# A change to a kernel

A Trainium2 kernel in raw Bass. Each change is traced through the code before it is run; then its result is given, and at the end why.

## The inputs

From the reference program:

~~~python
kernel_name = 'mk_perceiver_d2_seqx_r8_e2c65c'
~~~

The reference program's inputs, by name, type and shape:

~~~text
x: float32 [4, 128, 128]
ctx_1024: float32 [4, 2048, 128]
L0_xattn_Wq: float32 [128, 128]
L0_xattn_bq: float32 [128]
L0_xattn_Wk: float32 [128, 128]
L0_xattn_bk: float32 [128]
L0_xattn_Wv: float32 [128, 128]
L0_xattn_bv: float32 [128]
L0_xattn_Wo: float32 [128, 128]
L0_xattn_bo: float32 [128]
L0_attn_W_in: float32 [128, 512]
L0_attn_conv_w: float32 [256, 1, 4]
L0_attn_conv_b: float32 [256]
L0_attn_W_x: float32 [256, 40]
L0_attn_W_dt: float32 [8, 256]
L0_attn_b_dt: float32 [256]
L0_attn_A_log: float32 [256, 16]
L0_attn_D: float32 [256]
L0_attn_W_out: float32 [256, 128]
L0_ffn_w_gate: float32 [512, 128]
L0_ffn_w_up: float32 [512, 128]
L0_ffn_w_down: float32 [128, 512]
L1_xattn_Wg: float32 [128, 128]
L1_xattn_bg: float32 [128]
L1_xattn_Wo: float32 [128, 128]
L1_xattn_bo: float32 [128]
L1_attn_w_qkv: float32 [384, 128]
L1_attn_w_proj: float32 [128, 128]
L1_attn_b_proj: float32 [128]
L1_attn_rel_bias_table: float32 [32, 16]
L1_ffn_W1: float32 [512, 128]
L1_ffn_b1: float32 [512]
L1_ffn_W2: float32 [128, 512]
L1_ffn_b2: float32 [128]
~~~

## The kernel

This version passes the check below. Parts that the changes do not touch are left out, as marked.

~~~python
from contextlib import ExitStack
import concourse.bass as bass
from concourse import mybir
ALU = mybir.AluOpType
ACT = mybir.ActivationFunctionType
F32 = mybir.dt.float32
BF16 = mybir.dt.bfloat16
AX = mybir.AxisListType.X
P = 128
NB = 4
D = 128
T = NB * P
NH, HD = 16, 8
HG = 4
NG = NH // HG
KEYS = 2048
NC = KEYS // P
# ... lines 18 to 20 left out
CONV = 4
# ... lines 22 to 24 left out
NBUCKET = 32
# ... lines 26 to 31 left out
BC = 2 * NS
DBC = 3 * BC + DTR
EARLY = [("x", T), ("ident", P), ("wqT", D), ("wkT", D), ("wvT", D)]
COLS = [("bq", 1), ("bk", 1), ("bv", 1), ("head_mask", HG), ("conv_b", DH), ("b_dt", DH), ("d_skip", DH),
        ("a_log", DH * NS), ("b1", IC), ("bg", 1), ("one_hot", BC), ("woT", D), ("head_rows", D)]
LATE = [("w_in", 4 * P), ("w_x", DH * DBC), ("w_dt", DH * P), ("w_out", DH * D), ("w_gateT", INNER),
# ... lines 38 to 53 stand in the diff
    at, out = 0, {}
    for name, width in fields:
        out[name] = (at, at + width)
        at += width
    return out, at
def two_layers(nc, early, cols, late, rows, ctx_T, taps, ctx, out):
    st = ExitStack()
    with st:
# ... lines 62 to 74 left out
        def C(name, i=0, n=1):
            return cols_sb[:, co[name][0] + i:co[name][0] + i + n]
        def L(name):
            return late_sb[:, la[name][0]:la[name][1]]
        def row(name):
            return rows_sb[:, ROWS.index(name), :]
        ident = E("ident")
        ctx_T_sb = sb("ctx_T_sb", [P, NB, NC, P])
# ... lines 83 to 92 left out
        rstd = sb("rstd", [P, NB])
# ... lines 94 to 100 left out
        v_T = sb("v_T", [P, P])
# ... lines 102 to 105 left out
        sum_ones = sb("sum_ones", [P, HG, HG, HD])
        inv_T = sb("inv_T", [P, P])
        attn_T = sb("attn_T", [P, 2, P])
        region = sb("region", [P, REGION])
        used = {}
        def turn(branch, shape, dt=F32, at=None):
# ... lines 112 to 115 left out
            at = used.get(branch, 0) if at is None else at
# ... lines 117 to 129 left out
        bc_parts = sb("bc_parts", [3 * BC, T], BF16)
# ... lines 131 to 134 left out
        w_tap = turn("ssm", [CONV, DH * P])
# ... lines 136 to 151 left out
        w_tmp = sb("w_tmp", [P, INNER])
# ... lines 153 to 184 left out
        sums = sb("sums", [P, NB])
# ... lines 186 to 203 left out
        bank = [st.enter_context(nc.psum_tensor(f"bank{i}", [P, 512], F32)) for i in range(8)]
# ... lines 205 to 212 left out
        def heads_bank(v):
            return bank[7 if v >= NB and v % 2 else 5]
        def late_proj(b):
            return bank[b - 2][:, 0:P]
        def by_act(w):
            return w % NG in COPIED_BY_ACT[w // (4 * NB)]
        def copies(w):
            n = sum(by_act(i) for i in range(w))
            return {"turned_act": n, "turned_dve": w - n}
        def copied(w):
            name = "turned_act" if by_act(w) else "turned_dve"
            return S[name], copies(w + 1)[name]
        def turned_xn(n, b):
            at = bank[[4 if b % 2 else 7, 6, 5 + b % 2, 7 if b == 3 else b][n]]
# ... lines 227 to 240 stand in the diff
            fin ext ext_ps ext_row rng z_inv z_out xnT_all xq8 hid_ps hid_sb h_round h_clip h_q h_q_last down8""".split()
        S = {n: sem("s_" + n) for n in names}
        ctx_T_in = [sem(f"s_ctx_T_in{b}") for b in range(NB)]
        ctx_T_rest_in = sem("s_ctx_T_rest_in")
        ctx_in = [sem(f"s_ctx_in{b}") for b in range(NB)]
        def done(ins, name):
            return ins.then_inc(S[name], 1)
        block = st.enter_context(nc.Block())
# ... lines 249 to 257 stand in the diff
                          rows.partition_broadcast(P)).then_inc(S["rows_in"], 16)
            sp_.dma_start(late_sb[:, :], late).then_inc(S["late_in"], 16)
            sp_.dma_start(w_tap[:, :, :].rearrange("p j c -> p (j c)"), taps.partition_broadcast(P)).then_inc(S["taps_in"], 16)
            for b in range(NB):
                sp_.dma_start(ctx_sb[:, b, :, :], ctx[b].rearrange("(p r) d -> p r d", r=NC)).then_inc(ctx_in[b], 16)
            sp_.wait_ge(S["bias_sb"], 1)
            sp_.wait_ge(S["state"], 2)
            skewed = bass.AP(bias_dram, 0, [[P * (REL + 2), NH], [REL + 2, P], [1, REL]])
            sp_.dma_start(skewed, bias_vec[:, None, 0:REL].to_broadcast([NH, P, REL])).then_inc(S["bias_out"], 16)
            sp_.wait_ge(S["bias_out"], 16)
            sp_.wait_ge(S["x_ready"], 3 * NB)
            by_query = bass.AP(bias_dram, P - 1, [[REL + 1, P], [P * (REL + 2), NH], [1, P]])
            sp_.dma_start(rel_bias[:, :, :], by_query).then_inc(S["bias_in"], 16)
            for b in (0, 2):
                sp_.wait_ge(S["x_ready"], 5 * NB + b + 1)
                sp_.dma_start(out[b], X[6][:, b, :]).then_inc(S["stored"], 16)
            sp_.wait_ge(S["stored"], 16 * NB)
        @block.gpsimd
        def _(pool):
            steps = [0]
            def link(ins):
                done(ins, "pool_step")
                steps[0] += 1
                pool.wait_ge(S["pool_step"], steps[0])
# ... lines 282 to 286 left out
            pool.wait_ge(S["early_in"], 16)
# ... lines 288 to 291 left out
            def add_bias(i, name):
# ... lines 293 to 295 left out
                else:
                    pool.wait_ge(S["early_in"], 16)
# ... lines 298 to 342 left out
        def _(act):
            steps = [0]
            def link(ins):
                done(ins, "act_step")
                steps[0] += 1
                act.wait_ge(S["act_step"], steps[0])
            def rsqrt_var(i, b):
                act.wait_ge(S["ln_mv"], NB * i + b + 1)
                link(act.activation(lnv[:, b:b + 1], mv[:, b, 1:2], ACT.Ln, bias=eps_col[:, :]))
                done(act.activation(rstd[:, b:b + 1], lnv[:, b:b + 1], ACT.Exp, scale=-0.5), "ln_rstd")
            def copy_xn_T(n, b):
                act.wait_ge(S["xnT"], NB * n + b + 1)
                dst = xn_pad[:, b, CONV - 1:] if n == 1 else xn_T[:, b * P:b * P + P]
                if n == 1:
                    act.wait_ge(S["pads"], 2)
                done(act.activation(dst, turned_xn(n, b), ACT.Copy), "xnT_sb")
            def keys(v):
                act.wait_ge(S["kv_ps"], 2 * v + 2 if v else 1)
                done(act.activation(k_T[:, v * P:v * P + P], bank[6][:, 0:P], ACT.Identity, bias=C("bk")), "k_sb")
            def values(v):
# ... lines 363 to 369 stand in the diff
                for hf in range(DH):
                    shared = conv_at[0][0] == conv_at[1][0]
                    act.wait_ge(S["conv_ps"], DH * i + (DH if shared else hf + 1))
                    at, col = conv_at[hf]
                    done(act.activation(u[:, hf, b0 * P:b1 * P], bank[at][:, col:col + n], ACT.Silu,
                                        bias=C("conv_b", hf)), "u")
            def gates(i):
                b0, b1, _, (gate_bank, at) = SSM_GROUPS[i]
                n = (b1 - b0) * P
                act.wait_ge(S["gates_ps"], i + 1)
# ... lines 380 to 386 left out
            def copy_probs(w):
                act.wait_ge(S["probs_T_ps"], w + 1)
                if w // NG >= 2:
                    act.wait_ge(S["sums_ps"], w // NG - 1)
                done(act.activation(probs_T[:, w % (2 * NG)].rearrange("p h k -> p (h k)"), turned_bank(w)[:, :],
                                    ACT.Copy), "turned_act")
            def exponentials(w):
                own = probs[:, w % 4].rearrange("p h k -> p (h k)")
                if w >= 4 * NB:
                    act.wait_ge(S["less_pool"], w - 4 * NB + 1)
                    done(act.activation(own, own, ACT.Exp), "probs")
                elif w % NG >= LESS_BY_DVE:
                    act.wait_ge(S["less_dve"], (NG - LESS_BY_DVE) * (w // NG) + w % NG - LESS_BY_DVE + 1)
                    done(act.activation(own, own, ACT.Exp), "probs")
                else:
# ... lines 402 to 404 left out
                    for j in range(HG):
                        ins = act.activation(probs[:, w % 4, j, :], bank[w % NG][:, j * P:j * P + P], ACT.Exp,
                                             bias=neg_max[:, w % 4, j:j + 1])
# ... lines 408 to 441 stand in the diff
                done(act.activation(ident_b[:, :], ident, ACT.Copy), "consts")
                done(act.activation(ident_255[:, :], ident[0:2 * IC, 0:2 * IC], ACT.Copy, scale=INV255), "consts")
            def rates():
                a_rates = a_neg[:, :, :].rearrange("p a n -> p (a n)")
                link(act.activation(a_rates, C("a_log", 0, DH * NS), ACT.Exp))
                done(act.activation(a_rates, a_rates, ACT.Copy, scale=-1.0), "a_neg")
            act.preload_act_table_set("natural_log_exp_and_others")
            act.wait_ge(S["early_in"], 16)
            act.wait_ge(S["eps_set"], 1)
            rsqrt_var(0, 0)
            rsqrt_var(0, 1)
            copy_xn_T(0, 0)
            rsqrt_var(0, 2)
            copy_xn_T(0, 1)
            rsqrt_var(0, 3)
            act.wait_ge(S["cols_in"], 16)
# ... lines 458 to 464 stand in the diff
            gates(1)
            channel_inputs(2)
            gates(2)
            for hf in range(DH):
                done(act.activation(skip[:, hf, :], ident, ACT.Copy, scale=C("d_skip", hf)), "skip")
            act.wait_ge(S["dbc_ps"], 1)
            done(act.activation(dt_low[96:96 + DTR, :], bank[6][96:96 + DTR, :], ACT.Copy), "dt_sb")
            done(act.activation(bc_parts[:, :], bank[6][0:3 * BC, :], ACT.Copy), "bc_hi")
            act.preload_act_table_set("natural_log_exp_and_others")
# ... lines 474 to 524 left out
            for b in range(NB):
                act.wait_ge(S["q_mul"], b // 2 + 1)
                done(act.activation(q_rnd[:, b, :], xn[:, b, :], ACT.Identity, scale=q_mul[:, b:b + 1],
                                    bias=round_col[:, :]), "q_rnd")
# ... lines 529 to 535 left out
            def round_hidden(b):
                act.wait_ge(S["h_mul"], b // 2 + 1)
                done(act.activation(h_rnd[:, b, :], hid[:, b, :], ACT.Identity, scale=h_mul[:, b:b + 1],
                                    bias=round_col[:, :]), "h_rnd")
# ... lines 540 to 581 left out
            for b in range(NB):
                act.wait_ge(S["shift"], b + 1)
                for g in range(4):
# ... lines 585 to 588 left out
                    done(act.activation(p2[:, b % 2, g, :], bank[g][:, :], ACT.Exp, bias=shift[:, b:b + 1],
                                        accum_out=part_sum[:, b, g:g + 1]), "p2")
                if b >= 1:
                    rsqrt_var(4, b - 1)
            copy_mix(NB - 1)
            for b in range(NB - 1):
                copy_xn_T(3, b)
            rsqrt_var(4, NB - 1)
# ... lines 597 to 604 stand in the diff
                act.wait_ge(S["xn"], 5 * NB + b + 1)
                done(act.activation(X[5][:, b, :], late_proj(b), ACT.Copy), "x_ready")
            act.wait_ge(S["z_out"], 1)
            for c in range(IC):
                act.wait_ge(S["hid_ps"], c + 1)
                done(act.activation(h_T[:, c, :], bank[c][:, :], ACT.Gelu, scale=zs[:, 0, 5:6],
                                    bias=C("b1", c)), "hid_sb")
# ... lines 612 to 621 left out
        def _(dve):
            steps = [0]
            def link(ins):
                done(ins, "dve_step")
                steps[0] += 1
                dve.wait_ge(S["dve_step"], steps[0])
# ... lines 628 to 633 left out
            def moments(i, b):
                if i:
                    dve.wait_ge(S["x_ready"], NB * (i - 1) + b + 1)
                link(dve.bn_stats(stats[:, b, :], X[i][:, b, :]))
                done(dve.bn_aggr(mv[:, b, :], stats[:, b, :]), "ln_mv")
            def normed(i, b):
                dve.wait_ge(S["ln_rstd"], NB * i + b + 1)
                done(dve.tensor_scalar(xn[:, b, :], X[i][:, b, :], mv[:, b, 0:1], rstd[:, b:b + 1],
                                       ALU.subtract, ALU.mult), "xn")
            def place_values(b, src):
                own = bass.AP(v_heads, b * HG * NG * HG * HD,
                              [[NB * HG * NG * HG * HD, P], [(NG * HG + 1) * HD, HG], [HG * HD, NG], [1, HD]])
# ... lines 646 to 652 stand in the diff
                                       apply_absolute_value=True), "w_red")
            def weight_sums():
                dve.wait_ge(S["bias_vec"], 1)
                done(dve.tensor_copy(bias_vec[:, :], bank[0][0:NH, 2 * P:4 * P]), "bias_sb")
                link(dve.tensor_reduce(w_pair[:, :], bank[0][0:2, P:2 * P], AX, ALU.max))
                link(dve.tensor_scalar(w_scale[:, 0:3], bank[0][:, 0:3], 1.0 / (INNER * D), 1e-5, ALU.mult, ALU.max))
                done(dve.tensor_scalar(w_diag[:, :], ident[0:2, 0:2], w_pair[:, 0:1], None, ALU.mult), "w_diag")
            def weight_inverses():
                dve.wait_ge(S["w_all"], 1)
                link(dve.tensor_scalar(w_scale[:, 3:5], bank[0][:, 8:10], INV127, 1e-8, ALU.mult, ALU.max))
                done(dve.reciprocal(w_inv[:, :], w_scale[:, :]), "w_scaled")
            def queries(ph, b):
                dve.wait_ge(S["q_ps"], (2 if b else 1) if ph == 0 else 3 + b // (NB - 1))
                dve.wait_ge(S["cols_in"], 16)
                cols = slice(b * P, b * P + P)
                src = bank[7][:, 0:P] if ph and b == NB - 1 else bank[5][:, cols]
                q = src[:, None, :].to_broadcast([P, HG, P])
                mask = C("head_mask", 0, HG)[:, :, None].to_broadcast([P, HG, P])
                if ph == 0:
                    ins = dve.scalar_tensor_tensor(q_heads[:, :, cols], q, C("bq"), mask, ALU.add, ALU.mult)
                else:
                    ins = dve.tensor_tensor(q_heads[:, :, cols], q, mask, ALU.mult)
                done(ins, "q_heads")
            def copy_probs(w):
                dve.wait_ge(S["probs_T_ps"], w + 1)
                if w // NG >= 2:
                    dve.wait_ge(S["sums_ps"], w // NG - 1)
# ... lines 680 to 691 stand in the diff
                    dve.wait_ge(S["probs"], w - 3)
                done(dve.tensor_reduce(neg_max[:, w % 4, :], bank[w % NG][:, :].rearrange("p (h k) -> p h k", h=HG),
                                       AX, ALU.max, negate=True), "neg_max")
            def less_maxima(w):
                dve.wait_ge(S["neg_max"], w + 1)
                if w >= 4:
                    dve.wait_ge(S["probs_T_ps"], w - 3)
                done(dve.tensor_tensor(probs[:, w % 4], bank[w % NG][:, :].rearrange("p (h k) -> p h k", h=HG),
                                       neg_max[:, w % 4, :, None].to_broadcast([P, HG, P]), ALU.add), "less_dve")
            def biased_maxima(w):
                t, g = w % (4 * NB), w % NG
                dve.wait_ge(S["scores"], w // NG + 1)
                dve.wait_ge(S["bias_in"], 16)
                if t >= 4:
                    dve.wait_ge(S["less_pool"], t - 3)
                for j in range(HG):
                    ins = dve.tensor_tensor_reduce(neg_biased[:, t % 4, j, :], bank[g][:, j * P:j * P + P],
                                                   rel_bias[:, HG * g + j, :], -1.0, HIGHEST,
                                                   ALU.add, ALU.min, neg_max[:, w % 4, j:j + 1])
                done(ins, "neg_max")
            def token_extremes(b):
                dve.wait_ge(S["xn"], 5 * NB + b + 1)
                dve.tensor_reduce(ext[:, 0, 0, b:b + 1], xn[:, b, :], AX, ALU.max)
                done(dve.tensor_reduce(ext[:, 0, 1, b:b + 1], xn[:, b, :], AX, ALU.min, negate=True), "ext")
            def project_add(i_out, ph, b):
                v = ph * NB + b
                dve.wait_ge(S["proj"], v + 1)
# ... lines 719 to 770 stand in the diff
                dve.wait_ge(S["ext_ps"], 2 * i + 2)
                link(dve.tensor_reduce(rng[:, i, :], bank[7][:, 256:256 + 2 * IC].rearrange("p (m c) -> p m c", m=2),
                                       AX, ALU.max))
            def affine_step(i):
                z = zs[:, i, :]
                link(dve.tensor_scalar(z[:, 0:1], rng[:, i, 0:1], rng[:, i, 1:2], 1e-8, ALU.add, ALU.max))
                done(dve.reciprocal(z[:, 1:2], z[:, 0:1]), "z_inv")
                dve.wait_ge(S["z_inv"], i + 1)
            def affine_bounds(i, w):
                z = zs[:, i, :]
                at = mark(dve.tensor_scalar(z[:, 7:8], rng[:, i, 1:2], z[:, 1:2], 255.0, ALU.mult, ALU.mult))
# ... lines 782 to 789 left out
            link(dve.memset(neg_round[:, :], -ROUND))
            dve.wait_ge(S["early_in"], 16)
            moments(0, 0)
            moments(0, 1)
            normed(0, 0)
            moments(0, 2)
            normed(0, 1)
            moments(0, 3)
# ... lines 798 to 804 stand in the diff
                done(dve.tensor_copy(bc_parts[0:end, :], bc_rest[0:end, :]), "bc_parts")
                dve.wait_ge(S["bc_parts"], 1 if end > BC else 2)
            for hf in range(DH):
                dve.wait_ge(S["sp_abs"], hf + 1)
                ins = dve.tensor_scalar(du[:, hf, :], bank[4 + hf][:, :], C("b_dt", hf), 0.0, ALU.add, ALU.max)
# ... lines 810 to 826 left out
            for k in range(NS * DH):
# ... lines 828 to 833 left out
                if k // DH in BY_PE:
                    dve.wait_ge(S["drive_pe"], DH * BY_PE.index(k // DH) + k % DH + 1)
# ... lines 836 to 848 left out
            dve.wait_ge(S["gate_sb"], len(SSM_GROUPS))
# ... lines 850 to 856 left out
            def token_steps(src, size, step, inv, mul, pair, ready, between=()):
                cols = slice(2 * pair, 2 * pair + 2)
                between = list(between) + [None] * 3
                at = mark(dve.tensor_reduce(size[:, cols], src[:, cols, :], AX, ALU.max, apply_absolute_value=True))
# ... lines 861 to 863 left out
                at = mark(dve.tensor_scalar(step[:, cols], size[:, cols], 1e-5, None, ALU.max))
# ... lines 865 to 867 left out
                at = mark(dve.reciprocal(inv[:, cols], step[:, cols]))
# ... lines 869 to 885 left out
            def hidden(b):
# ... lines 887 to 933 left out
            for b in range(NB):
# ... lines 935 to 947 left out
                if b >= 1:
                    normed(4, b - 1)
            finish_gated(NB - 1)
# ... lines 951 to 957 stand in the diff
                done(dve.bn_aggr(mv[:, b, :], stats[:, b, :]), "ln_mv")
            def late_normed(b):
                dve.wait_ge(S["ln_rstd"], 5 * NB + b + 1)
                done(dve.tensor_scalar(xn[:, b, :], late_proj(b), mv[:, b, 0:1], rstd[:, b:b + 1],
                                       ALU.subtract, ALU.mult), "xn")
            late_moments(2)
            copy_probs(8 * NB - 1)
# ... lines 965 to 1012 left out
        def _(pe):
            def mm(dst, lhsT, rhs, start=True, stop=True):
                return pe.matmul(dst, lhsT, rhs, start=start, stop=stop)
            def turn_xn(i, n, b):
                pe.wait_ge(S["xn"], NB * i + b + 1)
                if n == 3:
                    pe.wait_ge(S["p2"] if b < 3 else S["x_ready"], 4 * NB)
                elif n == 1:
                    pe.wait_ge(S["v_sb"], NB)
                    if b:
                        pe.wait_ge(S["xnT_sb"], NB * n + b)
                elif b >= 2:
                    pe.wait_ge(S["xnT_sb"], NB * n + b - 1)
                if n == 0 and b == 0:
                    pe.wait_ge(S["wz"], HG)
                done(pe.transpose(turned_xn(n, b), xn[:, b, :], ident), "xnT")
            def keep_warm(n, at):
# ... lines 1030 to 1050 stand in the diff
                pe.wait_ge(S["w_red"], 2)
                pe.wait_ge(S["w_red_act"], 3)
                mm(bank[0][:, 0:3], ones[:, :], w_red[:, 0:3])
                pe.transpose(bank[0][0:2, P:2 * P], w_red[:, 3:5], ident)
                done(mm(bank[0][0:NH, 2 * P:4 * P], L("bias_table")[0:NBUCKET, :], L("bias_hot")[0:NBUCKET, :]), "bias_vec")
            def spread_maxima():
                pe.wait_ge(S["w_diag"], 1)
                done(mm(bank[0][:, 8:10], ones[0:2, :], w_diag[:, :]), "w_all")
            def channels(i, part):
# ... lines 1060 to 1069 left out
                pe.wait_ge(S["w_tap"], CONV)
# ... lines 1071 to 1075 left out
            def self_queries_keys(b0, b1):
# ... lines 1077 to 1079 left out
                if b0:
                    pe.wait_ge(S["v_sb"], 2 * NB)
                    pe.wait_ge(S["q_heads"], 2 * NB - 1)
                    q_at, k_at = bank[7][:, 0:P], bank[5][:, cols]
                done(mm(q_at, L("wqkvT")[:, 0:D], xn_T[:, cols]), "q_ps")
                done(mm(k_at, L("wqkvT")[:, D:2 * D], xn_T[:, cols]), "kv_ps")
            def self_values():
                pe.wait_ge(S["xnT_sb"], 4 * NB)
                for b in range(NB):
                    ins = mm(bank[7][:, b * P:b * P + P], xn_T[:, b * P:b * P + P], L("wqkvT")[:, 2 * D:3 * D])
                done(ins, "v_ps")
# ... lines 1091 to 1098 stand in the diff
                for j in range(HG):
                    ins = pe.transpose(turned_bank(w)[:, j * P:j * P + P], probs[:, w % 4, j, :], ident)
                done(ins, "probs_T_ps")
            def by_heads(v, col, left):
                for j in range(HG):
                    for g in range(NG):
                        ins = mm(heads_bank(v)[32 * g:32 * g + 32, col:col + P], left(j, g),
                                 probs_T[:, (4 * v + g) % (2 * NG), j, :], j == 0, j == HG - 1)
                return ins
            def heads(ph, b):
# ... lines 1109 to 1111 left out
                pe.wait_ge(S["v_sb"], v + 1)
# ... lines 1113 to 1116 left out
                elif b == 0:
                    pe.wait_ge(S["k_sb"], NB + 3)
# ... lines 1119 to 1123 left out
            def head_sums(ph, b):
                pe.wait_ge(S["sum_ones"], HG)
                done(by_heads(ph * NB + b, P, lambda j, g: sum_ones[:, j].rearrange("p k d -> p (k d)")), "sums_ps")
            def scores(ph, b):
                cols = slice(b * P, b * P + P)
                pe.wait_ge(S["k_sb"], b + 1 if ph == 0 else NB + (1, 2, 2, 3)[b])
                pe.wait_ge(S["q_heads"], ph * NB + b + 1)
                if b and ph == 0:
                    pe.wait_ge(S["probs"], NG * (b - 1) + LESS_BY_DVE)
                    pe.wait_ge(S["less_dve"], (NG - LESS_BY_DVE) * b)
                elif b:
                    pe.wait_ge(S["neg_max"], 4 * NB + NG * b)
                for j in range(HG):
                    for g in range(NG):
# ... lines 1138 to 1188 stand in the diff
            pe.wait_ge(S["early_in"], 16)
            pe.wait_ge(S["wz"], HG)
            turn_xn(0, 0, 0)
            turn_xn(0, 0, 1)
# ... lines 1193 to 1199 stand in the diff
                cols = slice(b0 * P, b1 * P)
                for hf in range(DH):
                    pe.wait_ge(S["u"], DH * i + hf + 1)
                    ins = mm(bank[6][0:DBC, cols], L("w_x")[:, hf * DBC:(hf + 1) * DBC], u[:, hf, cols],
                             hf == 0, hf == DH - 1)
            done(ins, "dbc_ps")
# ... lines 1206 to 1209 left out
            pe.wait_ge(S["bc_parts"], 2)
            pe.wait_ge(S["consts"], 2)
            def spread_b(n):
# ... lines 1213 to 1216 left out
                else:
                    pe.wait_ge(S["gate_sb"], len(SSM_GROUPS))
# ... lines 1219 to 1241 left out
            def drive(k):
                n, hf = k // DH, k % DH
                pe.wait_ge(S["du_B"], BY_PE.index(n) + 1)
# ... lines 1245 to 1389 left out
                mix(b, 3)
            for b in range(NB - 1):
# ... lines 1392 to 1398 stand in the diff
                pe.wait_ge(S["neg_max"], 8 * NB)
                mm(late_proj(b), ident, xb[:, b, :], True, False)
                pe.wait_ge(S["attn"], v + 1)
                done(mm(late_proj(b), attn_T[:, v % 2, :], L("w_projT"), False, True), "proj")
            def turn_last_xn(b):
                pe.wait_ge(S["xn"], 5 * NB + b + 1)
                ins = pe.transpose(bank[6][:, b * P:b * P + P], xn[:, b, :], ident)
                if b == NB - 1:
                    done(ins, "xnT_all")
            def extremes(i):
                pe.wait_ge(S["ext"], NB + i)
                done(pe.transpose(bank[7][0:2 * IC, 384:512], ext[:, i, :, :].rearrange("p m c -> p (m c)"), ident),
                     "ext_ps")
# ... lines 1412 to 1419 stand in the diff
            late_project(3)
            for b in range(NB):
# ... lines 1422 to 1440 left out
def buckets():
    import math
    import numpy as np
    half, exact, far = NBUCKET // 2, NBUCKET // 4, 128
# ... lines 1445 to 1455 left out
    def rows_of(m, at=0):
# ... lines 1457 to 1507 left out
~~~

## The check

Each version is built for the chip and then run in the instruction-level simulator with its race detector on. The run must end, and the outputs must be finite and agree with the reference within bounds. A version can fail by a data race, a semaphore race, a deadlock, NaN or inf, wrong values, a read of memory that it has not written, or a refusal by the build. The simulator fills memory that was never written with NaN and refuses most reads of bytes that still belong to an earlier tile.

## Change 1, to the kernel above

~~~diff
--- before.py
+++ after.py
@@ -38,16 +38,17 @@
         ("w_upT", INNER), ("w_downT", INNER), ("w1T", INNER), ("w2T", INNER), ("wgT", D), ("wo1", D),
         ("wqkvT", 3 * D), ("w_projT", D), ("bias_table", NH), ("bias_hot", 2 * P)]
 ROWS = ["bo0", "bo1", "b_proj", "b2"]
-HEADS, SUMS, SCALE, PROJECT, ADD, RSTD, NORM, TURN = 6, 7, 7, 8, 8, 9, 10, 12
-COPIED_BY_ACT = (1, 3), (0, 1, 2)
+STAGES = (dict(heads=6, sums=7, inverse=7, scale=7, project=8, add=9, rstd=10, norm=10, turn=12),
+          dict(heads=5, sums=5, inverse=5, scale=7, project=8, add=8, rstd=9, norm=11))
+COPIED_BY_ACT = (0, 2), (0, 1, 2)
 LESS_BY_DVE = 2
-def due(t, stage):
-    b = (t - stage) // NG
-    return b if (t - stage) % NG == 0 and 0 <= b < NB else None
-STEPS = NG * (NB - 1) + TURN + 1, 4 * NB
+def due(ph, t, stage):
+    at = t - STAGES[ph][stage]
+    return at // NG if at % NG == 0 and 0 <= at // NG < NB else None
+STEPS = NG * (NB - 1) + STAGES[0]["turn"] + 1, 4 * NB
 BY_PE = tuple(range(5, NS, 2))
-CHANNELS = {17: [(0, 0)], 20: [(0, 1)], 21: [(0, "gates"), (1, "gates"), (1, 0), (1, 1)]}
-FILLS = {"early_in": 20, "first_exp": 18, "bc_parts": 16, "hidden": 12, "hidden_rest": 12, "swiglu_out": 4}
+CHANNELS = {19: [(0, 0)], 20: [(0, 1)], 21: [(0, "gates"), (1, "gates"), (1, 0), (1, 1)]}
+FILLS = {"early_in": 22, "ctx_rest": 8, "first_scores": 3, "first_exp": 18, "bc_parts": 16, "hidden": 12, "hidden_rest": 12, "swiglu_out": 4}
 SSM_GROUPS = [(0, 2, [(1, 0), (1, 2 * P)], (0, 0)), (2, 3, [(2, 0), (2, P)], (2, 2 * P)),
               (3, 4, [(3, 0), (5, 0)], (4, 0))]
 def places(fields):
@@ -227,14 +228,10 @@
             return at[:, 3 * P:4 * P] if n == 1 else at[:, b * P:b * P + P]
         def turned_xq(b):
             return bank[0 if b % 2 else 7][:, 0:P // 2].bitcast(BF16)
-        def kv_bank(v, i):
-            return bank[4 if v == 0 and i == 1 else 6]
-        def v_tok_at(v):
-            return bank[6 if v else 4][:, 2 * P:3 * P]
         names = """taps_in early_in cols_in late_in rows_in bias_out bias_in stored consts ones_set eps_set act_step dve_step
             pool_step w_red w_diag w_all w_scaled w_quant bias_vec bias_sb ln_mv ln_rstd xn xnT xnT_sb x_ready
             xb_ready q_ps q_heads wz kv_ps k_sb vT_sb v_tok_ps v_ps v_sb scores neg_max probs probs_T_ps
-            turned_act turned_dve less_dve less_pool sum_ones sums_ps attn proj gates_ps conv_ps w_tap u gate_sb dbc_ps
+            turned_act turned_dve less_dve less_pool sum_ones sums_ps inv_sum attn proj gates_ps conv_ps w_tap u gate_sb dbc_ps
             bc_hi bc_parts dt_sb dt_ps sp_abs sp_exp dt_base delta delta_rest du du_rest read_last skip a_neg pads w_red_act b_ps c_ps c_sb
             decay drive drive_pe b_tok_ps b_tok duT duT_sb du_B state read y y2 out_ps q_mul q_rnd h_mul h_rnd xq q_gate xqT xqT_sb gate_ps up_ps silu
             hid hq hqT hqT_sb down g_ps g_sb g_scores c_gate_ps c_gate row_max shift p2 p2T p2T_sb mix mix_sb
@@ -249,9 +246,9 @@
         @block.sync
         def _(sp_):
             sp_.dma_start(early_sb[:, :], early).then_inc(S["early_in"], 16)
-            for half, here in ((slice(0, NC // 2), ctx_T_in[0]), (slice(NC // 2, NC), ctx_T_rest_in)):
-                sp_.dma_start(ctx_T_sb[:, 0, half, :], ctx_T[0][:, half, :]).then_inc(here, 16)
+            sp_.dma_start(ctx_T_sb[:, 0, 0:NC // 2, :], ctx_T[0][:, 0:NC // 2, :]).then_inc(ctx_T_in[0], 16)
             sp_.dma_start(cols_sb[:, :], cols).then_inc(S["cols_in"], 16)
+            sp_.dma_start(ctx_T_sb[:, 0, NC // 2:NC, :], ctx_T[0][:, NC // 2:NC, :]).then_inc(ctx_T_rest_in, 16)
             for b in range(1, NB):
                 sp_.dma_start(ctx_T_sb[:, b, :, :], ctx_T[b]).then_inc(ctx_T_in[b], 16)
             sp_.dma_start(rows_sb[:, :, :].rearrange("p r d -> p (r d)"),
@@ -363,7 +360,7 @@
                 act.wait_ge(S["kv_ps"], 2 * v + 2)
                 if v:
                     act.wait_ge(S["v_tok_ps"], v)
-                done(act.activation(v_T[:, :], kv_bank(v, 1)[:, P:2 * P], ACT.Identity, bias=C("bv")), "vT_sb")
+                done(act.activation(v_T[:, :], bank[6][:, P:2 * P], ACT.Identity, bias=C("bv")), "vT_sb")
             def channel_inputs(i):
                 b0, b1, conv_at, _ = SSM_GROUPS[i]
                 n = (b1 - b0) * P
@@ -408,34 +405,52 @@
                     done(ins, "probs")
             def sum_weights(i):
                 act.wait_ge(S["late_in"], 16)
+                if i:
+                    act.wait_ge(S["w_red_act"], i)
                 done(act.activation(w_tmp[:, :], L(w_names[i]), ACT.Abs, accum_out=w_red[:, i:i + 1]), "w_red_act")
-            def attention(ph):
-                for t in range(STEPS[ph]):
-                    w = ph * 16 + t
-                    if ph == 0 and t % NG == 0 and 1 <= t <= 4 * NB:
+            def inverse(v):
+                act.wait_ge(S["sums_ps"], v + 1)
+                if v:
+                    act.wait_ge(S["attn"], v)
+                link(act.activation(inv_T[:, :], heads_bank(v)[:, P:2 * P], ACT.Ln))
+                done(act.activation(inv_T[:, :], inv_T[:, :], ACT.Exp, scale=-1.0), "inv_sum")
+            def first_attention():
+                for t in range(STEPS[0]):
+                    b, g = t // NG, t % NG
+                    if g == 2 and b < NB:
+                        copy_probs(t - 2)
+                    if b < NB:
+                        exponentials(t)
+                    if t == 1:
+                        values(0)
+                    if t == 3 or g == 1 and 0 < b < NB - 1:
+                        keys(b + 1)
+                        values(b + 1)
+                    if g == 3 and b < NB:
+                        copy_probs(t - 1)
+                    if t in (2, 6, 10):
+                        (constants, rates, lambda: sum_weights(0))[b]()
+                    if t in (13, 14):
+                        sum_weights(t - 12)
+                    if due(0, t, "inverse") is not None:
+                        inverse(due(0, t, "inverse"))
+                    if due(0, t, "rstd") is not None:
+                        rsqrt_var(1, due(0, t, "rstd"))
+                        if due(0, t, "rstd") == NB - 1:
+                            act.preload_act_table_set("silu_and_others")
+                    if due(0, t, "turn") is not None:
+                        copy_xn_T(1, due(0, t, "turn"))
+            def second_attention():
+                for t in range(STEPS[1]):
+                    w = 4 * NB + t
+                    exponentials(w)
+                    if due(1, t, "inverse") is not None:
+                        inverse(NB + due(1, t, "inverse"))
+                    if t >= 1 and by_act(w - 1):
                         copy_probs(w - 1)
-                    if t < 4 * NB:
-                        exponentials(w)
-                    if ph == 0 and t == 0:
-                        values(0)
-                    if ph == 0 and t % NG == 1 and t // NG + 1 < NB:
-                        keys(t // NG + 1)
-                        values(t // NG + 1)
-                    if ph == 0 and t % NG == 3 and t < 4 * NB:
-                        copy_probs(w - 2)
-                    if ph == 1 and t >= 1 and by_act(w - 1):
-                        copy_probs(w - 1)
-                    if ph == 0 and t in (2, 6, 10):
-                        (constants, rates, lambda: sum_weights(0))[t // NG]()
-                    if ph == 0 and t in (13, 14):
-                        sum_weights(t - 12)
-                    if due(t, RSTD) is not None:
-                        rsqrt_var(1 if ph == 0 else 5, due(t, RSTD))
-                        if ph == 0 and due(t, RSTD) == NB - 1:
-                            act.preload_act_table_set("silu_and_others")
-                    if ph == 0 and due(t, TURN) is not None:
-                        copy_xn_T(1, due(t, TURN))
-                    if ph == 1 and t == 4:
+                    if due(1, t, "rstd") is not None:
+                        rsqrt_var(5, due(1, t, "rstd"))
+                    if t == 4:
                         self_keys(NB - 1, NB)
             def constants():
                 done(act.activation(one_hot_b[:, :], C("one_hot", 0, BC), ACT.Copy), "consts")
@@ -458,7 +473,7 @@
             keys(0)
             copy_xn_T(0, 2)
             copy_xn_T(0, 3)
-            attention(0)
+            first_attention()
             channel_inputs(0)
             channel_inputs(1)
             gates(0)
@@ -597,8 +612,9 @@
             self_keys(0, 1)
             self_keys(1, NB - 1)
             copy_xn_T(3, NB - 1)
-            attention(1)
+            second_attention()
             rsqrt_var(5, 2)
+            inverse(2 * NB - 1)
             rsqrt_var(5, 3)
             act.preload_act_table_set("gelu_and_others")
             for b in (2, 3):
@@ -646,7 +662,7 @@
                 return dve.tensor_copy(own, src.rearrange("p (g j d) -> p j g d", g=NG, j=HG))
             def keys_values(v):
                 dve.wait_ge(S["v_tok_ps"], v + 1)
-                done(place_values(v, v_tok_at(v)), "v_sb")
+                done(place_values(v, bank[6][:, 2 * P:3 * P]), "v_sb")
             def reduce_weight(i):
                 dve.wait_ge(S["late_in"], 16)
                 done(dve.tensor_reduce(w_red[:, i:i + 1], L(w_names[i]), AX, ALU.add if i < 3 else ALU.max,
@@ -680,12 +696,10 @@
                 done(dve.tensor_copy(probs_T[:, w % (2 * NG)].rearrange("p h k -> p (h k)"),
                                      turned_bank(w)[:, :]), "turned_dve")
             def scaled(v):
-                dve.wait_ge(S["sums_ps"], v + 1)
+                dve.wait_ge(S["inv_sum"], v + 1)
                 if v >= 2:
                     dve.wait_ge(S["proj"], v - 1)
-                at = heads_bank(v)
-                link(dve.reciprocal(inv_T[:, :], at[:, P:2 * P]))
-                done(dve.tensor_tensor(attn_T[:, v % 2, :], at[:, 0:P], inv_T[:, :], ALU.mult), "attn")
+                done(dve.tensor_tensor(attn_T[:, v % 2, :], heads_bank(v)[:, 0:P], inv_T[:, :], ALU.mult), "attn")
             def maxima(w):
                 dve.wait_ge(S["scores"], w // NG + 1)
                 if w >= 4:
@@ -719,52 +733,56 @@
                 dve.wait_ge(S["xb_ready"], 1 if ph == 0 else 3)
                 done(dve.tensor_tensor(X[i_out][:, b, :], heads_bank(v)[:, 2 * P:3 * P], xb[:, b, :], ALU.add), "x_ready")
                 moments(i_out, b)
-            def attention(ph):
-                i_out = 1 if ph == 0 else 5
-                for t in range(STEPS[ph]):
-                    w, g, b = ph * 16 + t, t % NG, t // NG
-                    if ph == 0 and g == 0 and 0 < b <= NB:
-                        copy_probs(w - 2)
-                        if b < NB:
-                            keys_values(b)
-                    if ph == 0 and t < 4 * NB:
-                        if g <= LESS_BY_DVE:
-                            maxima(w)
-                        if g == LESS_BY_DVE:
-                            maxima(w + 1)
-                        if g >= LESS_BY_DVE:
-                            less_maxima(w)
-                        if g == 3:
-                            copy_probs(w - 3)
-                    if ph == 1 and t < 4 * NB:
-                        biased_maxima(w)
-                    if ph == 0 and t == 1:
+            def first_attention():
+                for t in range(STEPS[0]):
+                    b, g = t // NG, t % NG
+                    if g == 0 and b < NB:
+                        for i in range(NG):
+                            maxima(t + i)
+                        for i in range(LESS_BY_DVE, NG):
+                            less_maxima(t + i)
+                    if t == 1:
+                        queries(0, 1)
                         dve.wait_ge(S["pads"], 1)
                         keys_values(0)
-                    query_steps = (1, 4, 5) if ph == 0 else (1, 3, 5)
-                    if t in query_steps:
-                        queries(ph, query_steps.index(t) + 1)
-                    if ph == 1 and t in (2, 3):
+                    if t == 3 or g == 2 and 0 < b < NB - 1:
+                        keys_values(b + 1)
+                    if g in (1, 3) and b < NB:
+                        copy_probs(t)
+                    if t in (2, 5):
+                        queries(0, (2, 5).index(t) + 2)
+                    if due(0, t, "scale") is not None:
+                        scaled(due(0, t, "scale"))
+                    if due(0, t, "add") is not None:
+                        project_add(1, 0, due(0, t, "add"))
+                    if t == 17:
+                        weight_sums()
+                    if due(0, t, "norm") is not None:
+                        normed(1, due(0, t, "norm"))
+                    if t in (11, 15):
+                        reduce_weight(3 if t == 11 else 4)
+                    if t == 18:
+                        weight_inverses()
+            def second_attention():
+                for t in range(STEPS[1]):
+                    w = 4 * NB + t
+                    biased_maxima(w)
+                    if t and not by_act(w - 1):
+                        copy_probs(w - 1)
+                    if t in (2, 3):
                         dve.wait_ge(S["v_ps"], 1)
                         for i in range(2):
                             i += 2 * (t - 2)
                             done(place_values(i, bank[7][:, i * P:i * P + P]), "v_sb")
-                    if ph == 1 and t >= 3 and not by_act(w - 3):
-                        copy_probs(w - 3)
-                    if due(t, SCALE) is not None:
-                        scaled(ph * NB + due(t, SCALE))
-                    if due(t, ADD) is not None:
-                        project_add(i_out, ph, due(t, ADD))
-                    if due(t, NORM) is not None:
-                        normed(i_out, due(t, NORM))
-                        if ph == 1:
-                            token_extremes(due(t, NORM))
-                    if ph == 0 and t in (11, 15):
-                        reduce_weight(3 if t == 11 else 4)
-                    if ph == 0 and t == 17:
-                        weight_sums()
-                    if ph == 0 and t == 18:
-                        weight_inverses()
+                    if t in (3, 5):
+                        queries(1, (3, 5).index(t) + 2)
+                    if due(1, t, "scale") is not None:
+                        scaled(NB + due(1, t, "scale"))
+                    if due(1, t, "add") is not None:
+                        project_add(5, 1, due(1, t, "add"))
+                    if due(1, t, "norm") is not None:
+                        normed(5, due(1, t, "norm"))
+                        token_extremes(due(1, t, "norm"))
             def range_of_all(i):
                 dve.wait_ge(S["ext_ps"], 2 * i + 1)
                 done(dve.tensor_reduce(ext_row[:, i:i + 1], bank[7][0:2 * IC, 384:512], AX, ALU.max), "ext_row")
@@ -798,7 +816,7 @@
             queries(0, 0)
             normed(0, 2)
             normed(0, 3)
-            attention(0)
+            first_attention()
             dve.wait_ge(S["bc_hi"], 1)
             for rest, end in ((bank[6], 2 * BC), (bc_rest, BC)):
                 link(dve.tensor_tensor(bc_rest[0:end, :], rest[0:end, :], bc_parts[0:end, :], ALU.subtract))
@@ -951,7 +969,8 @@
             moments(4, NB - 1)
             queries(1, 0)
             normed(4, NB - 1)
-            attention(1)
+            queries(1, 1)
+            second_attention()
             def late_moments(b):
                 dve.wait_ge(S["proj"], NB + b + 1)
                 link(dve.bn_stats(stats[:, b, :], late_proj(b)))
@@ -1030,21 +1049,23 @@
                 for _ in range(n):
                     mm(bank[at][:, 0:2 * P], ones[:, :].bitcast(BF16)[:, 0:P], ones[:, :].bitcast(BF16))
             def keys_values(v, i):
-                if v >= 2:
+                if i == 0 and v:
                     pe.wait_ge(S["v_sb"], v)
-                elif v == 1:
+                elif v == 0 and i == 1:
                     pe.wait_ge(S["k_sb"], 1)
                 for j in range(HG):
+                    if v == i == 0 and j == HG // 2:
+                        keep_warm(FILLS["ctx_rest"], 7)
                     pe.wait_ge(ctx_T_rest_in if v == 0 and j >= HG // 2 else ctx_T_in[v], 16)
                     for g in range(NG):
-                        ins = mm(kv_bank(v, i)[32 * g:32 * g + 32, i * P:i * P + P],
+                        ins = mm(bank[6][32 * g:32 * g + 32, i * P:i * P + P],
                                  wz[:, i, j, g].rearrange("p k d -> p (k d)"),
                                  ctx_T_sb[:, v, NG * j + g, :], j == 0, j == HG - 1)
                 done(ins, "kv_ps")
             def turn_values(v):
                 pe.wait_ge(S["k_sb"], v + 1)
                 pe.wait_ge(S["vT_sb"], v + 1)
-                done(pe.transpose(v_tok_at(v), v_T[:, :], ident), "v_tok_ps")
+                done(pe.transpose(bank[6][:, 2 * P:3 * P], v_T[:, :], ident), "v_tok_ps")
             def weight_sums():
                 pe.wait_ge(S["late_in"], 16)
                 pe.wait_ge(S["ones_set"], 1)
@@ -1091,8 +1112,8 @@
             def turn_probs(w, fills=0):
                 if w % (4 * NB) >= 2:
                     pe.wait_ge(*copied(w - 2))
-                elif w % (4 * NB) == 1:
-                    pe.wait_ge(S["v_sb" if w < 4 * NB else "k_sb"], 1 if w < 4 * NB else NB + 2)
+                elif w == 4 * NB + 1:
+                    pe.wait_ge(S["k_sb"], NB + 2)
                 for _ in range(fills):
                     mm(turned_bank(w)[:, 0:2 * P], ones[:, :].bitcast(BF16)[:, 0:P], ones[:, :].bitcast(BF16))
                 pe.wait_ge(S["probs"], w + 1)
@@ -1138,51 +1159,60 @@
                         rows = slice(32 * g, 32 * g + 32)
                         ins = mm(bank[g][:, j * P:j * P + P], q_heads[rows, j, cols], k_T[rows, cols])
                 done(ins, "scores")
-            def attention(ph):
-                w_o = C("woT", 0, D) if ph == 0 else L("w_projT")
-                lag = 1 if ph == 0 else 2
-                for t in range(STEPS[ph]):
+            def project(v, w_o):
+                pe.wait_ge(S["attn"], v + 1)
+                done(mm(heads_bank(v)[:, 2 * P:3 * P], attn_T[:, v % 2, :], w_o), "proj")
+            def first_attention():
+                for t in range(STEPS[0]):
                     b, g = t // NG, t % NG
-                    if t < 4 * NB and g == 0:
-                        scores(ph, b)
-                    if ph == 0 and t == 0:
+                    if 1 <= t <= 4 * NB:
+                        turn_probs(t - 1)
+                    if g == 0 and b < NB:
+                        scores(0, b)
+                    if t == 0:
                         turn_xn(0, 0, 2)
                         turn_xn(0, 0, 3)
                         pe.wait_ge(S["xnT_sb"], NB)
                         done(mm(bank[5][:, P:T], E("wqT"), xn_T[:, P:T]), "q_ps")
                         pe.wait_ge(S["wz"], 2 * HG)
                         keys_values(0, 1)
-                    if ph == 1 and t == 0:
+                    if t == 1:
+                        turn_values(0)
+                    if due(0, t, "project") is not None:
+                        project(due(0, t, "project"), C("woT", 0, D))
+                    if t == 2 or g == 0 and 0 < b < NB - 1:
+                        keys_values(b + 1, 0)
+                        keys_values(b + 1, 1)
+                    if t == 17:
+                        weight_sums()
+                    if due(0, t, "heads") is not None:
+                        heads(0, due(0, t, "heads"))
+                    if due(0, t, "sums") is not None:
+                        head_sums(0, due(0, t, "sums"))
+                    if t == 3 or g == 2 and 0 < b < NB - 1:
+                        turn_values(b + 1)
+                    if due(0, t, "turn") is not None:
+                        turn_xn(1, 1, due(0, t, "turn"))
+                    for group, part in CHANNELS.get(t, ()):
+                        channels(group, part)
+                    if t == 18:
+                        spread_maxima()
+            def second_attention():
+                for t in range(STEPS[1]):
+                    if t % NG == 0:
+                        scores(1, t // NG)
+                    if t == 0:
                         turn_xn(4, 3, NB - 1)
                         self_values()
-                    if ph == 0 and g == 1 and b + 1 < NB:
-                        keys_values(b + 1, 1)
-                    if 0 <= t - lag < 4 * NB:
-                        turn_probs(ph * 16 + t - lag, FILLS["first_exp"] if ph == 1 and t == lag else 0)
-                    if ph == 0 and t == 1:
-                        turn_values(0)
-                    if ph == 0 and g == 3 and b + 1 < NB:
-                        turn_values(b + 1)
-                    if due(t, HEADS) is not None:
-                        heads(ph, due(t, HEADS))
-                    if due(t, SUMS) is not None:
-                        head_sums(ph, due(t, SUMS))
-                    if due(t, PROJECT) is not None:
-                        v = ph * NB + due(t, PROJECT)
-                        pe.wait_ge(S["attn"], v + 1)
-                        done(mm(heads_bank(v)[:, 2 * P:3 * P], attn_T[:, v % 2, :], w_o), "proj")
-                    if ph == 0 and g == 0 and b + 1 < NB:
-                        keys_values(b + 1, 0)
-                    if ph == 0 and t == 17:
-                        weight_sums()
-                    if ph == 0 and due(t, TURN) is not None:
-                        turn_xn(1, 1, due(t, TURN))
-                    if ph == 0:
-                        for group, part in CHANNELS.get(t, ()):
-                            channels(group, part)
-                    if ph == 0 and t == 18:
-                        spread_maxima()
-                    if ph == 1 and t == 4:
+                    if t >= 2:
+                        turn_probs(4 * NB + t - 2, FILLS["first_exp"] if t == 2 else 0)
+                    if due(1, t, "heads") is not None:
+                        heads(1, due(1, t, "heads"))
+                    if due(1, t, "sums") is not None:
+                        head_sums(1, due(1, t, "sums"))
+                    if due(1, t, "project") is not None:
+                        project(NB + due(1, t, "project"), L("w_projT"))
+                    if t == 4:
                         self_queries_keys(NB - 1, NB)
             pe.wait_ge(S["ones_set"], 1)
             keep_warm(FILLS["early_in"], 7)
@@ -1193,7 +1223,8 @@
             pe.wait_ge(S["xnT_sb"], 1)
             done(mm(bank[5][:, 0:P], E("wqT"), xn_T[:, 0:P]), "q_ps")
             keys_values(0, 0)
-            attention(0)
+            keep_warm(FILLS["first_scores"], 7)
+            first_attention()
             for part in (0, 1, "gates"):
                 channels(2, part)
             for i, (b0, b1, _, _) in enumerate(SSM_GROUPS):
@@ -1392,7 +1423,7 @@
                 turn_xn(4, 3, b)
             project_mix(NB - 1)
             self_queries_keys(0, NB - 1)
-            attention(1)
+            second_attention()
             def late_project(b):
                 v = NB + b
                 pe.wait_ge(S["xb_ready"], 3)
@@ -1412,8 +1443,8 @@
                 pe.wait_ge(S["ext_row"], i + 1)
                 done(mm(bank[7][:, 256:256 + 2 * IC], ext_row[:, i:i + 1].to_broadcast([2 * IC, P]), ident_255[:, :]),
                      "ext_ps")
+            late_project(2)
             turn_probs(8 * NB - 2)
-            late_project(2)
             turn_probs(8 * NB - 1)
             heads(1, 3)
             head_sums(1, 3)
~~~

### Trace

1. Hunks, in order.
- Constants: per-phase `STAGES`; phase 0 `COPIED_BY_ACT` (0, 2); `CHANNELS` 17→19; new `FILLS`.
- `kv_bank` and `v_tok_at` removed; semaphore `inv_sum` added.
- SP: `cols` DMA moves before the second `ctx_T` half.
- ACT `values`: always `bank[6]`.
- ACT: `sum_weights` self-wait; new `inverse` (`inv_T`, `heads_bank`); attention split.
- ACT calls; `inverse(7)` after `rsqrt_var(5, 2)`.
- DVE `keys_values`: `bank[6]`; `scaled` waits `inv_sum`; attention split; `queries(1, 1)` moved.
- PE `keys_values`, `turn_values`: `bank[6]`, new waits, `keep_warm` into `bank[7]`.
- PE `turn_probs` loses the `v_sb` wait at w=1; attention split; `late_project(2)` moved.

2. Counts, phase 0. Copies run for ACT w=0,2,4,…,14 (t=2,3,6,7,…) and DVE w=1,3,…,15. Both are ascending, matching `copies`. `kv_ps` order is (0,0),(0,1),(1,0),(1,1), matching 2v+2. `inverse` runs for v=0..3 at t=7,11,15,19, v=4,5,6 at phase 1 t=5,9,13, then v=7. `inv_sum` reaches 8 in order. `Ln` reads PSUM on ACT, which is legal.

3. Deadlock at the start of phase 0?
- PE t=0: `scores`(0), `keys_values(0, 1)` after `k_sb`≥1 (ACT `keys(0)`, before the loop).
- PE t=1: `turn_probs(0)` needs ACT exp(0), which needs DVE t=0 maxima. Then `turn_values(0)` needs ACT t=1 `values(0)`. Both are met.
- PE t=2: `turn_probs(1)`, then `keys_values(1, 0)` needs `v_sb`≥1, from DVE t=1 `keys_values(0)`.
- DVE t=1 `copy_probs(1)` needs `probs_T_ps`≥2, given at PE t=2. DVE t=3 `keys_values(1)` needs `v_tok_ps`≥2.
- PE t=3: `turn_probs(2)` needs ACT t=2 copy(0) and exp(2). `turn_values(1)` needs ACT t=3 `keys(1)`, `values(1)`, which need `kv_ps`≥4 (PE t=2). Met.
- PE t=4: `turn_probs(3)` needs DVE copy(1), already done. `scores(0, 1)` needs `q_heads`≥2 (DVE t=1). `keys_values(2, 0)` needs `v_sb`≥2 (DVE t=3).
No cycle here.

4. Deadlock mid-loop and at the end?
- DVE t=4 maxima(4..7) wait `probs`≥1..4. `less_maxima(6, 7)` wait `probs_T_ps`≥3, 4, given by PE t=4 before `scores`.
- DVE t=5 `copy_probs(5)` needs PE t=6 `turn_probs(5)`. That needs copied(3) (DVE t=3) and exp(5).
- PE t=6 `heads(0, 0)`, then `turn_values(2)` needs ACT t=5. DVE t=6 follows.
- PE t=7: `turn_probs(6)` needs ACT t=6 copy(4); then `head_sums(0)`.
- ACT t=7: exp(7), copy(6), `inverse(0)` on `sums_ps`≥1.
- DVE t=7: `copy_probs(7)` needs PE t=8 `turn_probs(7)`, first at t=8, needing copied(5) and exp(7). Then `scaled(0)`.
- PE t=8: `scores(0, 2)` needs `q_heads`≥3 (t=2) and `less_dve`≥4, then `project(0)` on `attn`≥1, which precedes DVE t=8. Met.
- ACT t=10 copy(8) and DVE t=9 copy(9) wait `sums_ps`≥1, given at t=7.
- PE t=17 `weight_sums` needs DVE t=11, 15 and ACT t=10, 13, 14. DVE t=17 runs `project_add`(2) first, with `proj`≥3 from PE t=16.
The chain stays acyclic.

5. `bank[6]` sharing. The Trainium skill, PSUM — Partial Sum Buffer, makes any two engines on one bank and quadrant a collision, disjoint columns included.
- `keys_values(0, 1)` waits `k_sb`≥1, after ACT's read.
- `turn_values(v)` waits `k_sb` and `vT_sb`. DVE reads after `v_tok_ps`. `keys_values(v, 0)` waits `v_sb`≥v.
- `keys(1)` waits `kv_ps`≥4, so both halves are written.
- `turn_xn(1, 1, ·)` writes `bank[6]` after `v_sb`≥4.
Each handoff has its wait.

6. The dropped `v_sb` wait. It guarded `bank[4]`, which suggests `turned_bank(1)` is bank 4; `turned_bank` is left out. `v_tok` no longer lives there. `turned_xn(0, 1)` and (0, 3) use `bank[4]`, and PE t=0 waits `xnT_sb`≥4 before any `turn_probs`. Closed by that wait.

7. New `keep_warm` into `bank[7]`. `turned_xn(0, 0)` is `bank[7]`, read by `copy_xn_T(0, 0)`. PE passes `pe.wait_ge(S["xnT_sb"], 1)` before `keys_values(0, 0)`, so both fills follow that read. `turn_xn(0, 0, 2)` writes `bank[7]` later on the same engine, and the same page says matmuls complete in program order. Safe.

8. `bank[5]` in phase 0.
- `inverse(v)` reads after `sums_ps`; `scaled` reads after `inv_sum`; `project` waits `attn`; `project_add` waits `proj`.
- `inv_T` is rewritten after `attn`≥v.
- `queries(0, 3)` reads `bank[5]` at DVE t=5; `heads(0, 0)` writes at PE t=6. `turn_probs(5)` there only waits copied(3), at DVE t=3, and `probs`≥6. In DVE t=5, `copy_probs(5)` waits `probs_T_ps`≥6 and only afterwards runs `queries(0, 3)`. PE proceeds from `turn_probs(5)` into `heads(0, 0)`, whose printed wait is `v_sb`≥1. The passing code also ran the query at t=5 with heads at 6, with no copy before it; the remaining waits of `heads` (lines 1109–1123) are left out, so this stays open.
- `heads(0, 1)` at PE t=10 against `project_add`(0), moved to DVE t=9: `turn_probs(9)` waits copied(7), at DVE t=7. The printed waits do not cover it; the same hidden lines decide.
- If a hidden wait exists, it creates no cycle: `probs_T_ps`≥6 and ≥10 precede `heads` on PE.

9. `bank[0]`: `weight_sums` at PE t=17 overwrites a score bank. `turn_probs(15)` at t=16 waited `probs`≥16, after exp(12) read `bank[0]` and after the maxima. `channels(0, 0)` (bank 1) moves later, to 19. `spread_maxima` waits `w_diag`, and `weight_inverses` waits `w_all`. Waits inside `channels` are left out; DVE `weight_inverses` keeps t=18.

10. Phase 1 schedule.
- DVE t: `biased_maxima(w)`, then `copy_probs(w - 1)` for t=4, 8, 12 (w-1=19, 23, 27). At t=4 it needs `turn_probs(19)`, PE t=5.
- PE t=4: `scores(1, 1)` needs `neg_max`≥20, `q_heads`≥6 (moved before the loop). `self_queries_keys(3, 4)` needs `v_sb`≥8, `q_heads`≥7 (DVE t=3). Met.
- PE t=5: `turn_probs(19)` needs copied(17) and exp(19); then `heads(1, 0)` needs `k_sb`≥7 from ACT t=4 `self_keys`, after exp(20), which follows `biased_maxima(20)`, before the DVE copy. Met.
- ACT t=5: exp(21) needs `biased_maxima(21)`, after DVE copy(19), which PE t=5 enables. Then `inverse(4)` needs `sums_ps`≥5, PE t=5, needing copies 16–19. ACT copied 18 at t=3. Met.
- ACT copy(20) follows, needing PE t=6. PE t=7 `turn_probs(21)` needs copied(19). No cycle.
- t=9: `heads(1, 1)` writes `bank[7]`. `queries(1, 3)` read it at DVE t=5, before copy(23) at t=8, which `heads` consumes.
- `heads(1, 0)` at t=5 writes `bank[5]`; `queries(1, 2)` is covered by `q_heads`≥7, `self_keys` by `k_sb`≥7.
- `heads(1, 2)` at PE t=13 against `project_add`(4) at DVE t=8: copy(27) at t=12 comes later on DVE.

11. Tail. `late_project(2)` waits `neg_max`≥32 and `attn`≥7 (`scaled(6)`, DVE t=15, after `inverse(6)` at ACT t=13). `biased_maxima(31)` needs `less_pool`≥12 only. ACT t=15 copy(30) needs `turn_probs(30)`, after `late_project(2)`; DVE needs nothing from ACT t=15. `rsqrt_var(5, 2)` needs `late_moments(2)`; `inverse(7)` needs `head_sums(1, 3)`, after DVE `copy_probs(31)`. Later DVE lines are left out. No printed cycle.

12. Values. Sums of max-shifted exponentials lie in [1, 128]; exp(−ln s) is finite and close to 1/s. The ln/exp set is preloaded; `inverse(3)` at t=19 precedes the silu preload at t=22.

13. Weighing. No deadlock, NaN or refusal follows from printed lines. The riskiest accesses are PE `heads` writes into `bank[5]` against DVE `queries(0, 3)` and `project_add`, decided by hidden waits in `heads`. The riskiest fully printed new access, ACT's rewrite of `inv_T`, is closed by `act.wait_ge(S["attn"], v)`. The version is expected to pass, with a data race on `bank[5]` as the leading alternative.

Verdict before the run: it passes the check (chance of passing: 60 in 100).

### Result

The version passed the check. It also gave the right result on a Trainium2 chip.

## Why change 1 passed

A near version failed with a data race:

~~~text
RaceCondition: Single-core race (core 0)
WRITE(w_tmp) without proper synchronization with prior op WRITE(w_tmp) which is Activation instruction #78, but this WRITE is only synchronized with Activation instructions through #72.
Prior Instruction I-469 : ACT Activation wait:S[s_late_in]>=16 out=[dt.float32@w_tmp_set:[[512, 128], [1, 512]], dt.float32@w_red_set+1:[[5, 128], [1, 1]]] in=[dt.float32@late_sb_set+1744:[[4832, 128], [1, 512]], 0, 1, 0] func=ActivationFunctionType.Abs  update:S[s_w_red_act]++1
[cut]
~~~

From that version to this one:

~~~diff
--- before.py
+++ after.py
@@ -406,4 +406,6 @@
             def sum_weights(i):
                 act.wait_ge(S["late_in"], 16)
+                if i:
+                    act.wait_ge(S["w_red_act"], i)
                 done(act.activation(w_tmp[:, :], L(w_names[i]), ACT.Abs, accum_out=w_red[:, i:i + 1]), "w_red_act")
             def inverse(v):
~~~

The fragile spot is `w_tmp`, which every `sum_weights(i)` on ACT overwrites whole. The message's prior write has `w_red_set+1`, so it is `sum_weights(1)` at t=13. The later write is likely `sum_weights(2)` at t=14.

In the kernel before the change `RSTD` was 9, so `rsqrt_var(1, 1)` ran at t=13, directly after `sum_weights(1)`. Its `link` made ACT wait for a later ACT instruction, which separated the two writes. The change sets `rstd=10`, moving that call to t=14, after `sum_weights(2)`. `inverse` falls on t=11 and 15. Only `copy_probs(12)` and `exponentials(14)` lie between the writes, and their waits trace back to earlier ACT work; the message reports synchronization through #72 against writer #78.

The added `act.wait_ge(S["w_red_act"], i)` keeps it right: for i=2 it needs the count 2, which arrives when `sum_weights(1)` completes.

The deciding rule comes from the message: two ACT instructions that write the same bytes need a wait or an explicit drain between them, even though they run on one engine. The Trainium skill (PSUM — Partial Sum Buffer) calls ScalarE's queue strict FIFO; no chip run of the near version is shown.

The trace in hindsight. The forecast was right, but the trace missed the line that the near version shows to matter: step 1 listed the `sum_weights` self-wait and no step tested it or the move of `rstd` from 9 to 10. Steps 3–5 and 10 carried the pass.

Step 11 is false in "needs `less_pool`≥12 only": `biased_maxima(31)` also waits `scores`≥8 and `bias_in`≥16. Its "DVE needs nothing from ACT t=15" holds only for the DVE work that `late_project(2)` waits on: `copy_probs(8 * NB - 1)` waits `probs_T_ps`≥32, and `turn_probs(8 * NB - 1)` needs `exponentials(31)` from ACT t=15.

Step 6 guessed `turned_bank`. Steps 8–11 rested on left-out lines of `heads`, `channels` and the DVE tail, and step 12 on the unprinted contents of `sum_ones`. The race detector reported nothing on `bank[5]`, which settles step 8's doubts about `queries(0, 3)` and `project_add` for the check.

To carry over. When a raw Bass reschedule moves a call that contains a self-wait such as `link`, list the same-engine writes to one buffer, scratch outputs like `w_tmp` included, that the wait used to separate, and confirm that a semaphore still orders each pair.
